# A change to a kernel

A Trainium2 kernel in raw Bass. Each change is traced through the code before it is run; then its result is given, and at the end why.

## The inputs

The reference program's inputs, by name, type and shape:

~~~text
x: float32 [12500, 128]
src: int32 [212500]
dst: int32 [212500]
edge_type_8: int32 [212500]
L0_gnn_w1: float32 [8, 128, 128]
L0_gnn_sl1: float32 [128, 128]
L0_gnn_b1: float32 [128]
L0_gnn_w2: float32 [8, 128, 128]
L0_gnn_sl2: float32 [128, 128]
L0_gnn_b2: float32 [128]
L1_gnn_W1: float32 [128, 128]
L1_gnn_b1: float32 [128]
L1_gnn_W2: float32 [128, 128]
L1_gnn_b2: float32 [128]
~~~

## The kernel

This version passes the check below. Parts that the changes do not touch are left out, as marked.

~~~python
import concourse.bass as bass
from concourse import mybir
from contextlib import ExitStack
F32 = mybir.dt.float32
I32 = mybir.dt.int32
BF16 = mybir.dt.bfloat16
ALU = mybir.AluOpType
ACT = mybir.ActivationFunctionType
AX = mybir.AxisListType
P = 128
D = 128
N = 12500
E = 212500
NREL = 8
EPS = 1e-5
KG = 7
GN = 64
TN = 16
TK = TN * NREL
RING = 8
PAIR = 2
PR = RING // PAIR
PT = PAIR * KG
BUFS = 2
UN = RING * KG
TB = 119
NTB = 14
NT = TB * NTB
# ... lines 29 to 39 stand in the diff
LASTN = N - (NCH - 1) * CH
LASTB = -(-LASTN // P)
NB = (NCH - 1) * CB + LASTB
NPAD = NB * P
assert LASTB == 2
ACC = NPAD + GN
NODE_BITS = 5
NODES = 1 << NODE_BITS
COLS = GN // NODES + 1
SPOTS = COLS * NODES
# ... lines 50 to 54 left out
class Chain:
    def __init__(self, eng, sem, base):
        self.eng, self.sem, self.base, self.n = eng, sem, base, 0
    def then(self, ins):
        ins.then_inc(self.sem, 1)
        self.n += 1
        self.eng.wait_ge(self.sem, self.base + self.n)
def gate(eng, passed):
    eng.sem_inc(passed, 1)
def bc_last(ap, n):
    return ap.unsqueeze(len(ap.shape)).broadcast_to([*ap.shape, n])
def build(nc, x, src, dst, rel, w1, sl1, b1, w2, sl2, b2, gw1, gb1, gw2, gb2, out):
    with ExitStack() as top:
        def sb(name, shape, dt=F32):
            return top.enter_context(nc.sbuf_tensor(name, shape, dt))
# ... lines 70 to 74 left out
        c.W = [sb("w1s", [P, NREL, D]), sb("w2s", [P, NREL, D])]
# ... lines 76 to 80 left out
        c.zeros_bf = sb("zeros_bf", [P, P], BF16)
        c.zeros = c.zeros_bf[:, 0:1].broadcast_to([P, CH])
        c.one_bf = sb("one_bf", [P, 1], BF16)
        c.eps = sb("eps", [P, 1])
        c.src_i = sb("src_i", [P, NT + UN], I32)
        c.node = sb("node", [P, NT])
        c.relf = sb("relf", [P, NT])
        c.lo_b = sb("lo_b", [P, NT])
# ... lines 89 to 95 stand in the diff
        c.found = sb("found", [NODES, DEG_COLS + COLS])
        c.spread = sb("spread", [NODES, SPREAD])
        c.deg = sb("deg", [P, NB])
        c.dinv = sb("dinv", [P, NB])
        c.acc = sb("acc", [P, ACC])
# ... lines 101 to 103 left out
        c.psum = [top.enter_context(nc.psum_tensor(f"bank{i}", [P, CH], F32)) for i in range(8)]
# ... lines 105 to 123 left out
class Blocks:
    def __init__(self, nc, ctx):
        def sb(name, shape, dt=F32):
            return ctx.enter_context(nc.sbuf_tensor(f"b_{name}", shape, dt))
        self.spot = sb("spot", [P, NT])
        self.gs_low, self.gs_block, self.gb_i = sb("gs_low", [P, NG], I32), sb("gs_block", [P, NG]), sb("gb_i", [1, NG], I32)
class Prologue:
    def __init__(self, nc, ctx, c, edges, loads, tile_lo_d, tile_hi_d):
        def sb(name, shape, dt=F32):
            return ctx.enter_context(nc.sbuf_tensor(f"p_{name}", shape, dt))
        def sem(name):
            return ctx.enter_context(nc.semaphore(f"p_{name}"))
        self.nc, self.c, self.edges, self.loads = nc, c, edges, loads
        self.tile_lo_d, self.tile_hi_d = tile_lo_d, tile_hi_d
        w = NTB * P
        part = [c.acc[0:TB, i * w:(i + 1) * w] for i in range(6)]
        by_block = lambda ap: ap.rearrange("p (j e) -> p j e", e=P)
        self.raw = [by_block(part[i].bitcast(I32)) for i in range(3)]
        self.rawf = [by_block(part[3 + i]) for i in range(3)]
        assert 6 * w <= ACC and NG % 2 == 0
        self.tlo, self.thi, self.tspan = sb("tlo", [TB, NTB]), sb("thi", [TB, NTB]), sb("tspan", [TB, NTB])
        self.pairs = NG // 2
        self.glo7, self.ghi7 = sb("glo7", [self.pairs, 2, KG]), sb("ghi7", [self.pairs, 2, KG])
        self.glo2, self.ghi2 = sb("glo2", [self.pairs, 2]), sb("ghi2", [self.pairs, 2])
        self.widest = sb("widest", [TB, 2])
        assert self.pairs == TB
        self.sp, self.spi = sb("sp", [1, 8]), sb("spi", [1, 2], I32)
        self.ilo, self.done, self.ends = sb("ilo", [P, IT]), sb("done", [P, IT]), sb("ends", [P, 1])
        self.iota_sb = sb("iota_sb", [P, TK])
        self.count, self.above = sb("count", [P, IT]), sb("above", [P, 1])
        (self.padded, self.consts, self.ident0, self.weights_in, self.dst_f, self.other_f, self.tiles, self.turned,
         self.placed, self.src_placed, self.tile_out, self.group_in, self.lo_in, self.steps, self.widest_ready,
         self.turned2, self.zeroed, self.ready, self.iota_in, self.iota_out) = (
            sem(n) for n in ("padded", "consts", "ident0", "weights_in", "dst_f", "other_f", "tiles", "turned",
# ... lines 158 to 164 stand in the diff
        before = (NTB - 1) * TB
        sync.wait_ge(self.padded, 3)
        for a, r, done in zip(self.edges, self.raw, self.raw_in):
            sync.dma_start(r[:, 0:NTB - 1, :], a[0:before * P].rearrange("(j p e) -> p j e", j=NTB - 1, p=TB)
# ... lines 169 to 174 left out
        for to, of in ((self.tile_lo_d, self.tlo), (self.tile_hi_d, self.thi)):
# ... lines 176 to 179 left out
        for to, of in ((self.glo7, self.tile_lo_d), (self.ghi7, self.tile_hi_d)):
            sync.dma_start(to[:, :, :], of.rearrange("(p g k) -> p g k", g=2, k=KG)).then_inc(self.group_in, 16)
        for to, of in self.loads:
            sync.dma_start(to[:], of).then_inc(self.weights_in, 16)
# ... lines 184 to 200 left out
    def pe(self, pe):
        c = self.c
        pe.wait_ge(self.consts, self.CONSTS)
        n = 0
        for a in range(3):
# ... lines 206 to 209 left out
            for j0 in range(0, NTB, 4):
                if n >= 8:
                    pe.wait_ge(self.placed, n - 7)
                for j in range(j0, min(j0 + 4, NTB)):
                    mm = pe.transpose(c.psum[n % 8][:, (j - j0) * TB:(j - j0 + 1) * TB], self.rawf[a][:, j, :],
                                      c.ident[0:TB, 0:TB])
                mm.then_inc(self.turned, 1)
# ... lines 217 to 220 left out
        for a in range(2):
            mm = pe.transpose(c.psum[6][0:1, a * P:a * P + TB], self.widest[:, a:a + 1], c.ident[0:TB, 0:TB])
        mm.then_inc(self.turned2, 1)
# ... lines 224 to 229 left out
    def act(self, act, first):
# ... lines 231 to 240 left out
        act.wait_ge(self.consts, self.CONSTS)
        zero(act, c, c.found[:, :]).then_inc(self.zeroed, 1)
        act.wait_ge(self.turned, 3 * self.BANKS)
        act.wait_ge(self.tiles, 2)
        zero(act, c, c.acc[:, :]).then_inc(self.zeroed, 1)
        act.wait_ge(self.ready, 1)
        act.wait_ge(self.src_placed, self.BANKS)
    def dve(self, dve):
# ... lines 249 to 255 stand in the diff
        dve.tensor_copy(self.rawf[0], self.raw[0]).then_inc(self.dst_f, 1)
        dve.wait_ge(self.dst_f, 1)
        dve.tensor_reduce(self.tlo[:, :], self.rawf[0], AX.X, ALU.min).then_inc(self.tiles, 1)
        dve.tensor_reduce(self.thi[:, :], self.rawf[0], AX.X, ALU.max).then_inc(self.tiles, 1)
        for a, to in ((0, c.node), (2, c.relf)):
            for m in range(self.BANKS):
                dve.wait_ge(self.turned, a * self.BANKS + m + 1)
                self.place(dve.tensor_copy, to, a, m).then_inc(self.placed, 1)
        ch = Chain(dve, self.steps, 0)
# ... lines 265 to 273 left out
        dve.tensor_reduce(self.widest[:, 1:2], self.ghi2[:, :], AX.X, ALU.max).then_inc(self.widest_ready, 1)
        ch.then(dve.tensor_reduce(self.ilo[:, :], c.glo[:, 0:IT * RING].rearrange("p (i h) -> p i h", h=RING), AX.X,
                                  ALU.min))
        dve.wait_ge(self.consts, self.CONSTS)
        ch.then(dve.scalar_tensor_tensor(self.done[:, :], self.ilo[:, :], self.above[:, 0:1], self.count[:, :],
                                         ALU.is_lt, ALU.mult))
        dve.tensor_reduce(self.ends[:, :], self.done[:, :], AX.X, ALU.max).then_inc(self.widest_ready, 1)
        dve.wait_ge(self.placed, 2 * self.BANKS)
# ... lines 282 to 286 left out
        sp, spi = self.sp, self.spi
        dve.wait_ge(self.turned2, 2)
        dve.tensor_copy(c.ends_i[0:1, 1:1 + NCH], c.psum[7][0:1, 0:NCH]).then_inc(self.consts, 1)
# ... lines 290 to 293 left out
        ch.then(dve.tensor_copy(sp[:, 2:3], spi[:, 1:2]))
        ch.then(dve.tensor_scalar(sp[:, 3:4], sp[:, 2:3], 1.0, None, ALU.add))
        ch.then(dve.tensor_scalar(sp[:, 4:5], sp[:, 0:1], float(TN), None, ALU.is_ge))
        ch.then(dve.tensor_scalar(sp[:, 5:6], sp[:, 1:2], float(GN), None, ALU.is_ge))
        ch.then(dve.tensor_tensor(sp[:, 4:5], sp[:, 4:5], sp[:, 5:6], ALU.max))
# ... lines 299 to 306 stand in the diff
        dve.wait_ge(self.src_placed, self.BANKS)
        dve.wait_ge(self.iota_out, 1)
        dve.sem_inc(self.ready, 1)
def by_group(a):
    return a[:, :].rearrange("p (g k) -> p g k", k=KG)
def zero(act, c, ap):
    return act.copy(ap, c.zeros_bf[0:ap.shape[0], 0:1].broadcast_to([*ap.shape]))
def window_columns(dve, c, ch, gs, start, t2):
# ... lines 315 to 322 stand in the diff
    b = c.blocks
    ch.then(dve.tensor_copy(b.gs_low[:, :], gs[:, :]))
    ch.then(dve.tensor_scalar(b.gs_low[:, :], b.gs_low[:, :], NODES - 1, None, ALU.bitwise_and))
    ch.then(dve.tensor_copy(b.gs_block[:, :], b.gs_low[:, :]))
    ch.then(dve.tensor_tensor(b.gs_block[:, :], gs[:, :], b.gs_block[:, :], ALU.subtract))
    ch.then(dve.tensor_scalar(b.gb_i[:, :], b.gs_block[0:1, :], 1.0 / NODES, float(DEG_COLS), ALU.mult, ALU.min))
    ch.then(dve.tensor_tensor(by_group(b.spot), by_group(c.node), bc_last(b.gs_block[:, :], KG), ALU.subtract))
def windows(dve, c, ch):
    t1, t2 = c.t
# ... lines 332 to 357 left out
class Chunk:
    def __init__(self, q, k, m, s=0, b=CB):
        self.k, self.m, self.s, self.b, self.n = k, m, s, b, b * P
        self.last = s == 1
        self.i = q if self.last else q * (NCH - 1) + k
        self.free = m + 1 - s
        self.cols = bass.ds(k * CH, self.n)
        self.blocks = bass.ds(k * CB, b)
# ... lines 366 to 368 left out
def by_chunk(eng, c, q, iteration, early, late):
# ... lines 370 to 377 left out
    with eng.Fori(0, NCH - 2) as k:
        m = eng.snap(q * NCH + k)
        reach(k)
        late(eng, [Chunk(q, k, m)], [Chunk(q, k + 1, m + 1)])
    two = last_two(q)
# ... lines 383 to 392 stand in the diff
            return ctx.enter_context(nc.semaphore(f"{tag}_{name}"))
# ... lines 394 to 401 stand in the diff
    def start(self, pe):
        pe.sem_inc(self.summed, self.incs * PR)
    def pairs_summed(self, q, i, p):
        return q * (self.incs * NGP) + (i * (self.incs * PR) + self.incs * (p + 1))
    def cols(self, p):
        return self.idx[:, p * PT:(p + 1) * PT]
    def first(self, act):
        for p in range(PR):
            act.copy(self.cols(p), self.c.src_i[:, p * PT:(p + 1) * PT]).then_inc(self.idx_ready, 1)
    def take(self, act, p, q, i):
        act.wait_ge(self.idx_ready, (q * (IT + 1) + i - 1) * PR + p + 1)
        act.wait_ge(self.summed, self.pairs_summed(q, i, p))
        act.copy(self.cols(p), self.c.src_i[:, bass.ds(i * UN + p * PT, PT)]).then_inc(self.idx_ready, 1)
    def again(self, act, q):
# ... lines 416 to 431 stand in the diff
            iteration(q, IT, LEFT)
        pool.sem_inc(self.cleared, 1)
        one_round(0)
        if ready is not None:
            pool.wait_ge(ready, 1)
            gate(pool, self.c.passed)
        rounds = rounds_of(pool, self.c, self.which, self.most)
        with pool.If(rounds > 1):
# ... lines 440 to 453 stand in the diff
    def sem(name):
        return ctx.enter_context(nc.semaphore(f"{tag}_{name}"))
    most = 4 * (N // GN + 1) + 1
    g = Gathers(nc, ctx, c, tag, table, 0, most, PAIR)
    summed = g.summed
    S = sb("S", [P, BUFS, PT, TK])
    agg = sb("agg", [P, RING, GN, NREL])
    c.t = [S[:, :, :, :].rearrange("p b k n -> p (b k n)")[:, 0:NT],
# ... lines 462 to 468 stand in the diff
    added = sem("added")
    counted = sem("counted")
    tallied = sem("tallied")
    tables = sem("tables")
# ... lines 473 to 479 stand in the diff
        if prologue:
            prologue.sync(sync)
        tail.sync(sync, rounds_of(sync, c, 0, most))
    @block.scalar
    def _(act):
        if prologue:
            prologue.act(act, g.first)
        else:
            g.first(act)
            zero(act, c, c.acc[:, :]).then_inc(zeroed, 1)
# ... lines 490 to 504 stand in the diff
        tail.end_act(act, rounds)
    @block.gpsimd
    def _(pool):
        if prologue:
# ... lines 509 to 511 left out
    def _(pe):
        g.start(pe)
        pe.sem_inc(mixed, 1)
        tail.start_pe(pe)
        if prologue:
            prologue.pe(pe)
        rounds = rounds_of(pe, c, 0, most)
        with pe.Fori(0, rounds) as q:
# ... lines 520 to 532 stand in the diff
                        pe.wait_ge(agg_out, n + (h + 1))
                        pe.matmul(agg_ps[j][:, :], c.zeros_bf[:, :], c.zeros, start=True, stop=False,
                                  skip_group_check=True)
                        if j == 0:
                            pe.wait_ge(hot_ready, np + (p + 1))
                            if counts:
                                pe.wait_ge(tallied, np + (p + 1))
                                for of in range(PAIR):
# ... lines 541 to 562 stand in the diff
        dve.sem_inc(added, 1)
        dve.sem_inc(agg_out, BUFS)
        dve.sem_inc(tallied, 1)
        if prologue:
# ... lines 567 to 575 left out
        def one_hot(p, q, i, ch):
            b = p % BUFS
            at = bass.ds(i * UN + p * PT, PT)
            dve.wait_ge(summed, g.pairs_summed(q, i, p - BUFS + PR))
            if counts:
# ... lines 581 to 597 stand in the diff
                gate(dve, c.passed)
            dve.end_ifs()
            dve.sem_inc(tables, 1)
            ch = Chain(dve, steps, q * round_steps)
            for p in range(BUFS):
# ... lines 603 to 641 stand in the diff
    tag = "r3"
    def sb(name, shape, dt=F32):
        return ctx.enter_context(nc.sbuf_tensor(f"{tag}_{name}", shape, dt))
    def sem(name):
        return ctx.enter_context(nc.semaphore(f"{tag}_{name}"))
# ... lines 647 to 649 left out
    S = sb("S", [P, BUFS, PT, GN])
    hot_ready = sem("hot_ready")
    added = sem("added")
    steps, table_steps, setup, zeroed = sem("steps"), sem("table_steps"), sem("setup"), sem("zeroed")
# ... lines 654 to 657 left out
        tail.sync(sync, rounds_of(sync, c, 1, most))
    @block.scalar
    def _(act):
        g.first(act)
# ... lines 662 to 669 stand in the diff
            g.again(act, q)
        tail.end_act(act, rounds)
    @block.gpsimd
# ... lines 673 to 675 left out
    def _(pe):
        g.start(pe)
        rounds = rounds_of(pe, c, 1, most)
# ... lines 679 to 696 stand in the diff
    def _(dve):
        dve.sem_inc(added, BUFS)
        tail.start_dve(dve)
# ... lines 700 to 702 left out
        def one_hot(p, q, i):
            dve.wait_ge(summed, g.pairs_summed(q, i, p - BUFS + PR))
            dve.tensor_tensor(
                S[:, p % BUFS, :, :], c.iota[:, 0:GN].unsqueeze(1).broadcast_to([P, PT, GN]),
                bc_last(c.key[:, bass.ds(i * UN + p * PT, PT)], GN), ALU.is_equal).then_inc(hot_ready, 1)
        per_table = 4
        with dve.Fori(0, rounds) as q:
# ... lines 710 to 712 left out
            ch.then(dve.tensor_tensor(by_group(c.key), by_group(c.node), bc_last(c.gs[:, :], KG), ALU.subtract))
            ch.then(dve.tensor_scalar(c.step_g[:, :], c.step_g[:, :], float(GN), None, ALU.add))
            assert ch.n == per_table
            for p in range(BUFS):
# ... lines 717 to 738 stand in the diff
        tail.end_dve(dve)
def rows(table, ch):
    return table[ch.cols, :].rearrange("(p a) f -> p a f", a=ch.b)
def rows_of_all(table, tile, ch):
# ... lines 743 to 746 left out
def load_rows(eng, to, table, ch, landed):
    if table.shape[0] == N:
        of, to = rows_of_all(table, to, ch)
        eng.dma_start(to, of).then_inc(landed, 16)
    else:
        eng.dma_start(to[:, :, :], rows(table, ch)).then_inc(landed, 16)
def rows_in(ch, tables=1):
    return (ch.i + 1) * (16 * tables)
def prefetched(sync, rounds, load, stores, settle):
    def store(*chunks):
        for one in stores:
            for ch in chunks:
                one(ch)
    with sync.Fori(0, rounds) as q:
# ... lines 761 to 766 left out
        two = last_two(q)
        before = Chunk(q, NCH - 3, q * NCH + (NCH - 3))
        for ch in two:
# ... lines 770 to 776 stand in the diff
def every(ch, a):
    return slice(a, a + ch.b * (P - 1) + 1, ch.b)
def turn_rows(pe, ch, to, of, ident):
    for a in range(ch.b):
        mm = pe.transpose(to[:, every(ch, a)], of[:, a, :], ident[:, :])
    return mm
def turn_nodes(pe, ch, to, of, ident):
    for a in range(ch.b):
        mm = pe.transpose(to[:, a * P:(a + 1) * P], of[:, every(ch, a)], ident[:, :])
    return mm
def turn_within(pe, ch, to, of, ident):
    for a in range(ch.b):
        mm = pe.transpose(to[:, a * P:(a + 1) * P], of[:, a, :], ident[:, :])
    return mm
class Sets:
    def __init__(self, nc, ctx, tag):
        self.nc, self.ctx, self.tag = nc, ctx, tag
# ... lines 794 to 799 left out
    def sb(self, name, shape):
        return self.ctx.enter_context(self.nc.sbuf_tensor(f"{self.tag}_{name}", shape, F32))
    def sem(self, name):
        return self.ctx.enter_context(self.nc.semaphore(f"{self.tag}_{name}"))
    def sems(self, name):
        return [self.sem(f"{name}{s}") for s in range(2)]
class Tail1:
    def __init__(self, nc, ctx, c, x, x1_d):
        new = Sets(nc, ctx, "d1")
        self.c, self.x, self.x1_d = c, x, x1_d
        self.xr, self.yr = new.by_rows("xr"), new.by_rows("yr")
        self.xT = self.pre = self.yT = new.by_cols("xT")
        self.x_in = new.sems("x_in")
        (self.x_turned, self.xT_done, self.selfed, self.pre_done, self.y_act, self.y_turned, self.y_done,
         self.out, self.stored, self.zeroed) = (
            new.sem(n) for n in ("x_turned", "xT_done", "selfed", "pre_done", "y_act", "y_turned", "y_done",
                                 "out", "stored", "zeroed"))
        last = c.psum[7][:, 0:LASTB * P]
        self.PT = self.PS = [c.psum[6], last]
        self.PO = [c.psum[4], last]
    def sync(self, sync, rounds):
# ... lines 821 to 823 left out
        def load(ch):
            sync.wait_ge(self.x_turned, ch.free)
            load_rows(sync, self.xr[ch.s], self.x, ch, self.x_in[ch.s])
        def store(ch):
            sync.wait_ge(self.y_done, ch.m + 2)
            sync.dma_start(rows(self.x1_d, ch), self.yr[ch.s][:, :, :]).then_inc(self.out, 16)
        def settle(ch, chunks=1):
# ... lines 831 to 833 left out
    def pe_early(self, pe, chunks):
        for ch in chunks:
            pe.wait_ge(self.x_in[ch.s], rows_in(ch))
            turn_rows(pe, ch, self.PT[ch.s], self.xr[ch.s], self.c.ident).then_inc(self.x_turned, 1)
        for ch in chunks:
# ... lines 839 to 842 left out
        for ch in chunks:
# ... lines 844 to 847 left out
    def act_early(self, act, chunks):
        for ch in chunks:
            act.wait_ge(self.x_turned, ch.m + 2)
            act.copy(self.xT[ch.s][:, :], self.PT[ch.s][:, :]).then_inc(self.xT_done, 1)
    def act_late(self, act, chunks, ahead):
        for ch in chunks:
# ... lines 854 to 869 left out
        for ch in chunks:
# ... lines 871 to 873 left out
        for ch in chunks:
# ... lines 875 to 879 left out
class Tail2:
    def __init__(self, nc, ctx, c, x, x1_d, z_d, feat_d, h_d):
        new = Sets(nc, ctx, "d2")
        self.c, self.x, self.x1_d, self.z_d, self.feat_d, self.h_d = c, x, x1_d, z_d, feat_d, h_d
        self.x1r, self.xr, self.rr, self.zr, self.fp, self.fr, self.hr = (
            new.by_rows(n) for n in ("x1r", "xr", "rr", "zr", "fp", "fr", "hr"))
        self.xT, self.pre, self.yT, self.zT = (new.by_cols(n) for n in ("xT", "pre", "yT", "zT"))
        self.st, self.mv = new.per_row("st", 6), new.per_row("mv", 2)
        self.sd, self.rstd = new.per_row("sd", 1), new.per_row("rstd", 1)
        self.x1_in, self.x_in = new.sems("x1_in"), new.sems("x_in")
        (self.x_turned, self.xT_done, self.selfed, self.pre_done, self.y_act, self.y_turned,
         self.res_done, self.var_done, self.sd_done, self.z_done, self.z_turned, self.zT_done, self.f_mm, self.f_pre, self.f_done,
         self.h_done, self.out, self.stored, self.steps, self.zeroed) = (
            new.sem(n) for n in ("x_turned", "xT_done", "selfed", "pre_done", "y_act", "y_turned",
                                 "res_done", "var_done", "sd_done", "z_done", "z_turned", "zT_done", "f_mm", "f_pre", "f_done",
                                 "h_done", "out", "stored", "steps", "zeroed"))
        self.spread, self.degs, self.roots, self.dinvs = (new.sem(n) for n in ("spread", "degs", "roots", "dinvs"))
        self.PD = c.psum[7][:, LASTB * P:LASTB * P + NB]
        last = c.psum[7][:, 0:LASTB * P]
        self.PT = self.PS = [c.psum[6], last]
        self.PO = self.PF = [c.psum[4], last]
        self.PZ = [c.psum[5], last]
    def sync(self, sync, rounds):
# ... lines 903 to 906 left out
        def load(ch):
            sync.wait_ge(self.x_turned, ch.free)
            load_rows(sync, self.x1r[ch.s], self.x1_d, ch, self.x1_in[ch.s])
            sync.wait_ge(self.res_done, ch.free)
            load_rows(sync, self.xr[ch.s], self.x, ch, self.x_in[ch.s])
# ... lines 912 to 920 left out
        def settle(ch, chunks=1):
# ... lines 922 to 924 left out
    def pe_early(self, pe, chunks):
        c = self.c
        for ch in chunks:
            pe.wait_ge(self.x1_in[ch.s], rows_in(ch))
            turn_rows(pe, ch, self.PT[ch.s], self.x1r[ch.s], c.ident).then_inc(self.x_turned, 1)
        for ch in chunks:
# ... lines 931 to 933 left out
    def pe_late(self, pe, chunks, ahead):
        c = self.c
        for ch in chunks:
# ... lines 937 to 940 left out
        for ch in chunks:
            pe.wait_ge(self.z_done, ch.m + 1)
            turn_within(pe, ch, self.PZ[ch.s], self.zr[ch.s], c.ident).then_inc(self.z_turned, 1)
        for ch in chunks:
            pe.wait_ge(self.zT_done, ch.m + 1)
            for a in range(ch.b):
                mm = pe.matmul(self.PF[ch.s][:, a * D:(a + 1) * D], self.zT[ch.s][:, a * P:(a + 1) * P], c.GW[0][:, :],
# ... lines 948 to 950 left out
        for ch in chunks:
# ... lines 952 to 954 left out
        for ch in chunks:
# ... lines 956 to 959 left out
        for ch in chunks:
# ... lines 961 to 963 left out
        for ch in chunks:
            act.wait_ge(self.z_turned, ch.m + 1)
            act.copy(self.zT[ch.s][:, :], self.PZ[ch.s][:, :]).then_inc(self.zT_done, 1)
        for ch in chunks:
# ... lines 968 to 970 left out
    def start_pe(self, pe):
        c = self.c
        for first, chunks, b in ((0, NCH - 1, CB), (NCH - 1, 1, LASTB)):
            per = b * P // NODES
            for a in range(b):
                at = first * CB + a
                to = self.PD[:, at:at + b * (chunks - 1) + 1:b]
                for j in range(per):
                    x, y = SPREAD0 - j * NODES + a, first * (CH // NODES) + j
                    mm = pe.matmul(to, c.spread[:, x:x + b * (P - 1) + 1:b],
# ... lines 981 to 996 left out
    def dve_late(self, dve, chunks, ahead):
        c = self.c
        for ch in chunks:
# ... lines 1000 to 1002 left out
        for ch in chunks:
# ... lines 1004 to 1007 left out
        steps = Chain(dve, self.steps, chunks[0].m * 4)
        for ch in chunks:
# ... lines 1010 to 1012 left out
        for ch in chunks:
# ... lines 1014 to 1018 left out
        for ch in chunks:
# ... lines 1020 to 1022 left out
        for ch in chunks:
# ... lines 1024 to 1030 left out
class Tail3:
    def __init__(self, nc, ctx, c, z_d, feat_d, out):
        new = Sets(nc, ctx, "d3")
        self.c, self.z_d, self.feat_d, self.result = c, z_d, feat_d, out
        self.fr, self.zr, self.ag, self.ur, self.rr, self.r2, self.o = (
            new.by_rows(n) for n in ("fr", "zr", "ag", "ur", "rr", "r2", "o"))
        self.aT, self.uT = new.by_cols("aT"), new.by_cols("uT")
        self.st, self.mv = new.per_row("st", 6), new.per_row("mv", 2)
        self.sd, self.rstd = new.per_row("sd", 1), new.per_row("rstd", 1)
        self.in_ = new.sems("in")
        (self.whole, self.aT_done, self.a_turned, self.u_done, self.u_turned, self.uT_done, self.v_mm,
         self.v_done, self.var_done, self.sd_done, self.o_done, self.out, self.stored, self.steps) = (
            new.sem(n) for n in ("whole", "aT_done", "a_turned", "u_done", "u_turned", "uT_done", "v_mm", "v_done",
                                 "var_done", "sd_done", "o_done", "out", "stored", "steps"))
        last = LASTB * P
        self.PA = self.PV = [c.psum[4], c.psum[6][:, 0:last]]
        self.PU = [c.psum[5], c.psum[7][:, 0:last]]
    def sync(self, sync, rounds):
        sync.sem_inc(self.v_done, 1)
        sync.sem_inc(self.stored, 1)
        def load(ch):
            sync.wait_ge(self.v_done, ch.free)
            load_rows(sync, self.fr[ch.s], self.feat_d, ch, self.in_[ch.s])
            load_rows(sync, self.zr[ch.s], self.z_d, ch, self.in_[ch.s])
        def store(ch):
            sync.wait_ge(self.o_done, ch.m + 1)
            o = self.o[ch.s]
            to, of = rows_of_all(self.result, o, ch)
            sync.dma_start(to, of).then_inc(self.out, 16)
        def settle(ch, chunks=1):
# ... lines 1061 to 1065 left out
    def pe_late(self, pe, chunks, ahead):
        c = self.c
        for ch in chunks:
# ... lines 1069 to 1071 left out
        for ch in chunks:
            pe.wait_ge(self.u_done, ch.m + 1)
            turn_within(pe, ch, self.PU[ch.s], self.ur[ch.s], c.ident).then_inc(self.u_turned, 1)
        for ch in chunks:
            pe.wait_ge(self.uT_done, ch.m + 1)
            for a in range(ch.b):
                mm = pe.matmul(self.PV[ch.s][:, a * D:(a + 1) * D], self.uT[ch.s][:, a * P:(a + 1) * P], c.GW[1][:, :],
# ... lines 1079 to 1083 left out
        for ch in chunks:
            act.wait_ge(self.whole, ch.m + 1)
            act.copy(self.aT[ch.s][:, :], self.c.acc[:, ch.cols]).then_inc(self.aT_done, 1)
        for ch in chunks:
            act.wait_ge(self.u_turned, ch.m + 1)
            act.copy(self.uT[ch.s][:, :], self.PU[ch.s][:, :]).then_inc(self.uT_done, 1)
        for ch in chunks:
# ... lines 1091 to 1099 left out
    def dve_late(self, dve, chunks, ahead):
        c = self.c
        dve.sem_inc(self.whole, len(chunks))
        steps = Chain(dve, self.steps, chunks[0].m * 6)
        for ch in chunks:
# ... lines 1105 to 1110 left out
        for ch in chunks:
# ... lines 1112 to 1114 left out
        for ch in chunks:
# ... lines 1116 to 1120 left out
        for ch in chunks:
# ... lines 1122 to 1129 left out
def stats(dve, steps, passed, r, st, mv, b):
    for a in range(b):
        ins = dve.bn_stats(st[:, a, :], r[:, a, :])
    steps.then(ins)
    gate(dve, passed)
    for a in range(b):
        ins = dve.bn_aggr(mv[:, a, :], st[:, a, :])
    steps.then(ins)
def normed(dve, steps, r, mv, rstd, z, b):
    for a in range(b):
        ins = dve.tensor_scalar(z[:, a, :], r[:, a, :], mv[:, a, 0:1], rstd[:, a, :], ALU.subtract, ALU.mult)
# ... lines 1141 to 1158 left out
~~~

## The check

Each version is built for the chip and then run in the instruction-level simulator with its race detector on. The run must end, and the outputs must be finite and agree with the reference within bounds. A version can fail by a data race, a semaphore race, a deadlock, NaN or inf, wrong values, a read of memory that it has not written, or a refusal by the build. The simulator fills memory that was never written with NaN and refuses most reads of bytes that still belong to an earlier tile. The race detector takes semaphore waits and drains, with what follows from them, as order. Queue order serves between TensorE's matmuls and transposes, except in the row-tile case below; on another engine it does not order a compute instruction's write after an earlier compute instruction's read, whatever the distance. It also counts as data races, when nothing orders them, two engines on one PSUM bank and 32-partition quadrant, reads included; two matmuls from different row tiles of one tiling mode into one bank and quadrant; and two Pool instructions in which different Q7 cores both read or both write the same 16 partitions, the cores being counted from each operand's start partition. A wait on an engine's compute instruction covers its earlier compute instructions. Most reads of SBUF or PSUM bytes last written under another tensor's name are refused, padding included.

## Change 1, to the kernel above

~~~diff
--- before.py
+++ after.py
@@ -29,11 +29,20 @@
 NG = NT // KG
 IT = NG // RING
 TILES = -(-E // P)
-FULL = [KG] * RING
-LEFT = [min(KG, TILES - g * KG) for g in range(IT * RING, NG)]
+class Part:
+    def __init__(self, at, tiles):
+        self.at, self.tiles, self.groups = at, tiles, len(tiles)
+        self.pairs = range(at, at + len(tiles) // PAIR)
+    def of(self, h):
+        return self.tiles[h - self.at * PAIR]
+FULL = Part(0, [KG] * RING)
+LEFT = Part(0, [min(KG, TILES - g * KG) for g in range(IT * RING, NG)])
+LEFT_PARTS = [Part(0, LEFT.tiles[:PAIR]), Part(1, LEFT.tiles[PAIR:])]
+ENDS = len(LEFT.pairs)
 NGP = NG // PAIR
-assert NT % KG == 0 and min(LEFT) > 0 and NG % PAIR == 0 and RING % PAIR == 0 and PR % BUFS == 0
-assert len(LEFT) % PAIR == 0 and PAIR * BUFS <= len(LEFT) < RING and PAIR == BUFS
+OFFS = 16
+assert NT % KG == 0 and min(LEFT.tiles) > 0 and NG % PAIR == 0 and RING % PAIR == 0 and PR % BUFS == 0
+assert LEFT.groups % PAIR == 0 and BUFS < ENDS < PR and PAIR == BUFS and PT <= OFFS
 CH = 512
 CB = CH // P
 NCH = -(-N // CH)
@@ -89,7 +98,7 @@
         c.glo = sb("glo", [P, NG])
         c.key = sb("key", [P, NT])
         c.gs = sb("gs", [P, NG])
-        c.off_i = sb("off_i", [1, NG, KG], I32)
+        c.off_i = sb("off_i", [1, NGP, OFFS], I32)
         c.gs_i = sb("gs_i", [1, NG], I32)
         c.gs8 = sb("gs8", [1, NG])
         c.step_t, c.step_g, c.carry = sb("step_t", [P, 1]), sb("step_g", [P, 1]), sb("carry", [P, 1])
@@ -158,7 +167,7 @@
                              "placed", "src_placed", "tile_out", "group_in", "lo_in", "steps", "widest_ready",
                              "turned2", "zeroed", "ready", "iota_in", "iota_out"))
         self.raw_in = [sem(f"raw_in{n}") for n in range(3)]
-    CONSTS = 11
+    CONSTS = 12
     BANKS = -(-NTB // 4)
     def sync(self, sync):
         full = E // P
@@ -249,7 +258,7 @@
         c = self.c
         for r, pad in zip(self.raw, (N, 0, 0)):
             dve.memset(r[:, NTB - 1, :], pad).then_inc(self.padded, 1)
-        for ap, value in ((c.zeros_bf[:, :], 0.0), (c.one_bf[:, :], 1.0), (c.eps[:, :], EPS),
+        for ap, value in ((c.zeros_bf[:, :], 0.0), (c.one_bf[:, :], 1.0), (c.off_i[:, :, :], 0), (c.eps[:, :], EPS),
                           (c.src_i[:, NT:], 0), (c.ends_i[:, 0:1], 0), (c.step_t[:, :], 0.0), (c.step_g[:, :], 0.0)):
             dve.memset(ap, value).then_inc(self.consts, 1)
         dve.wait_ge(self.raw_in[0], 48)
@@ -299,8 +308,12 @@
         ch.then(dve.tensor_scalar(sp[:, 5:6], sp[:, 3:4], float(GN // TN), -1.0, ALU.mult, ALU.add))
         ch.then(dve.tensor_tensor(sp[:, 5:6], sp[:, 5:6], sp[:, 4:5], ALU.mult))
         ch.then(dve.tensor_scalar(sp[:, 2:3], sp[:, 5:6], 1.0, None, ALU.add))
-        ch.then(dve.tensor_reduce(sp[:, 6:7], c.glo[0:1, IT * RING:], AX.X, ALU.min))
-        ch.then(dve.tensor_scalar(sp[:, 6:7], sp[:, 6:7], float((NCH - 2) * CH), None, ALU.is_lt))
+        for at, part in enumerate(LEFT_PARTS):
+            first = IT * RING + part.at * PAIR
+            ch.then(dve.tensor_reduce(sp[:, 6 + at:7 + at], c.glo[0:1, first:first + part.groups], AX.X, ALU.min))
+            ch.then(dve.tensor_scalar(sp[:, 6 + at:7 + at], sp[:, 6 + at:7 + at], float((NCH - 2 + at) * CH), None,
+                                      ALU.is_lt))
+        ch.then(dve.tensor_tensor(sp[:, 6:7], sp[:, 6:7], sp[:, 7:8], ALU.max))
         ch.then(dve.tensor_scalar(c.rounds_i[:, :], sp[0:1, 2:4], sp[0:1, 6:7], None, ALU.add))
         dve.wait_ge(self.consts, self.CONSTS + 1)
         dve.wait_ge(self.weights_in, 16 * len(self.loads))
@@ -315,8 +328,11 @@
     gsb = bc_last(gs[:, :], KG)
     ch.then(dve.scalar_tensor_tensor(by_group(t2), gsb, float(GN - TN), by_group(start), ALU.add, ALU.min))
     ch.then(dve.tensor_scalar(c.gs8[:, :], gs[0:1, :], float(NREL), None, ALU.mult))
-    ch.then(dve.scalar_tensor_tensor(c.off_i[:, :, :], by_group(t2)[0:1, :, :], float(NREL), bc_last(c.gs8[:, :], KG),
-                                     ALU.mult, ALU.subtract))
+    by_pair = lambda ap: ap.rearrange("o (p j) -> o p j", j=PAIR)
+    ch.then(dve.scalar_tensor_tensor(
+        c.off_i[:, :, 0:PT].rearrange("o p (j k) -> o p j k", k=KG),
+        t2[0:1, :].rearrange("o (p j k) -> o p j k", j=PAIR, k=KG), float(NREL),
+        bc_last(by_pair(c.gs8[:, :]), KG), ALU.mult, ALU.subtract))
     ch.then(dve.tensor_scalar(c.gs_i[:, :], gs[0:1, :], float(NPAD), None, ALU.min))
     ch.then(dve.tensor_tensor(t2[:, :], c.node[:, :], t2[:, :], ALU.subtract))
 def node_blocks(dve, c, ch, gs):
@@ -383,10 +399,14 @@
     early(eng, two[1:])
     reach(NCH - 2)
     reach(NCH - 1)
-    iteration(IT, LEFT)
-    late(eng, two, [])
+    for part, chunk in zip(LEFT_PARTS, two):
+        iteration(IT, part)
+        late(eng, [chunk], [])
 def rounds_of(eng, c, which, most):
     return eng.value_load(c.rounds_i[0:1, which:which + 1], min_val=1, max_val=most)
+def halves(part, h):
+    tiles = part.of(h)
+    return (tiles + 1) // 2 if part is not FULL and h >= (ENDS - 1) * PAIR else tiles
 class Gathers:
     def __init__(self, nc, ctx, c, tag, table, which, most, incs):
         def sem(name):
@@ -394,8 +414,8 @@
         self.c, self.table, self.which, self.most, self.incs = c, table, which, most, incs
         self.rows = ctx.enter_context(nc.sbuf_tensor(f"{tag}_rows", [P, UN, D], F32))
         self.idx = ctx.enter_context(nc.sbuf_tensor(f"{tag}_idx", [P, UN], I32))
-        self.landed = [sem(f"landed{h}") for h in range(RING)]
-        assert [s.num - self.landed[0].num for s in self.landed] == list(range(RING))
+        self.landed = [sem(f"landed{h}") for h in range(RING + PAIR)]
+        assert [s.num - self.landed[0].num for s in self.landed] == list(range(RING + PAIR))
         self.cleared = sem("cleared")
         self.idx_ready = sem("idx_ready")
         self.summed = sem("summed")
@@ -416,16 +436,17 @@
         for p in range(PR):
             self.take(act, p, q + 1, 0)
     def run(self, pool, ready):
-        def iteration(q, i, tiles):
-            for p in range(len(tiles) // PAIR):
+        def iteration(q, i, part):
+            for p in part.pairs:
                 pool.wait_ge(self.idx_ready, (q * (IT + 1) + i) * PR + p + 1)
                 gate(pool, self.c.passed)
                 for h in range(p * PAIR, (p + 1) * PAIR):
-                    for s in range(h * KG, h * KG + tiles[h]):
+                    for k in range(part.of(h)):
+                        s, slot = h * KG + k, h if k < halves(part, h) else RING + h % PAIR
                         pool.indirect_dma_start(
                             out=self.rows[:, s, :], out_offset=None, in_=self.table[:, :],
                             in_offset=bass.IndirectOffsetOnAxis(ap=self.idx[:, s:s + 1], axis=0)
-                        ).then_inc(self.landed[h], 16)
+                        ).then_inc(self.landed[slot], 16)
         def one_round(q):
             with pool.Fori(0, IT) as i:
                 iteration(q, i, FULL)
@@ -440,14 +461,18 @@
             with pool.Fori(1, rounds) as q:
                 pool.wait_ge(self.summed, q * (self.incs * NGP) + self.incs * PR)
                 gate(pool, self.c.passed)
-                landed = range(self.landed[0].num, self.landed[0].num + RING)
+                landed = range(self.landed[0].num, self.landed[0].num + len(self.landed))
                 pool.dma_reset(landed)
                 pool.sem_clear(landed)
                 pool.sem_inc(self.cleared, 1)
                 one_round(q)
         pool.end_ifs()
-    def wait_rows(self, pe, h, i, tiles):
-        pe.wait_ge(self.landed[h], (i * KG + tiles[h]) * 16)
+    def wait_rows(self, pe, part, h, i, k):
+        tiles, half = part.of(h), halves(part, h)
+        if k == 0:
+            pe.wait_ge(self.landed[h], (i * KG + half) * 16)
+        elif k == half:
+            pe.wait_ge(self.landed[RING + h % PAIR], (tiles - half) * 16)
 def relational_sum(nc, ctx, c, tag, table, W, tail, prologue):
     def sb(name, shape, dt=F32):
         return ctx.enter_context(nc.sbuf_tensor(f"{tag}_{name}", shape, dt))
@@ -462,7 +487,7 @@
            agg[:, :, :, :].rearrange("p h n r -> p (h n r)")[:, 0:NT]]
     counts = prologue is not None
     hot = sb("hot", [P, BUFS, PT, SPOTS], BF16) if counts else None
-    part = sb("part", [P, BUFS, PAIR, SPOTS], BF16) if counts else None
+    placed = sb("placed", [P, BUFS, PAIR, SPOTS], BF16) if counts else None
     hot_ready = sem("hot_ready")
     agg_out = sem("agg_out")
     mixed = sem("mixed")
@@ -473,7 +498,7 @@
     steps, table_steps, setup = sem("steps"), sem("table_steps"), sem("setup")
     zeroed, zeros = (prologue.zeroed, 2) if prologue else (sem("zeroed"), 1)
     agg_ps, mix_ps, cnt_ps = c.psum[0:2], c.psum[2], c.psum[5][0:NODES, 0:PAIR * COLS]
-    NIT = IT + 1
+    NIT = IT + ENDS
     block = ctx.enter_context(nc.Block())
     @block.sync
     def _(sync):
@@ -490,15 +515,15 @@
         tail.start_act(act)
         rounds = rounds_of(act, c, 0, most)
         with act.Fori(0, rounds) as q:
-            def iteration(i, tiles):
+            def iteration(i, part):
                 n = act.snap(q * NG + i * RING)
                 act.wait_ge(mixed, q * NIT + i + 1)
                 gate(act, c.passed)
-                for h in range(len(tiles)):
+                for h in range(part.at * PAIR, part.at * PAIR + part.groups):
                     act.wait_ge(summed, n + (h + 1 + RING))
                     act.copy(agg[:, h, :, :], agg_ps[h % BUFS][:, :].rearrange("p (n r) -> p n r", r=NREL)
                              ).then_inc(agg_out, 1)
-                    if tiles is FULL and h % PAIR == PAIR - 1:
+                    if part is FULL and h % PAIR == PAIR - 1:
                         g.take(act, h // PAIR, q, i + 1)
             by_chunk(act, c, q, iteration, tail.act_early, tail.act_late)
             g.again(act, q)
@@ -520,13 +545,20 @@
             pe.wait_ge(tables, q + 1)
             pe.wait_ge(g.cleared, q + 1)
             gate(pe, c.passed)
-            def iteration(i, tiles):
+            def iteration(i, part):
                 n = pe.snap(q * NG + i * RING)
                 np = pe.snap(q * NGP + i * PR)
-                for p in range(len(tiles) // PAIR):
+                def mix(at, h0, groups):
+                    pe.wait_ge(agg_out, n + (h0 + groups + BUFS))
+                    pe.wait_ge(added, q * NIT + i + (at + 1))
+                    for r in range(NREL):
+                        mm = pe.matmul(mix_ps[:, 0:groups * GN], W[:, r, :], agg[:, h0:h0 + groups, :, r],
+                                       start=(r == 0), stop=(r == NREL - 1))
+                    mm.then_inc(mixed, 1)
+                for p in part.pairs:
                     pb = p % BUFS
                     _, offs = nc.values_load_multi_w_load_instructions(
-                        c.off_i[0:1, bass.ds(i * RING + p * PAIR, PAIR), :], engines=bass.OrderedEngineSet([pe.engine]),
+                        c.off_i[0:1, bass.ds(i * PR + p, 1), :], engines=bass.OrderedEngineSet([pe.engine]),
                         min_val=0, max_val=(GN - TN) * NREL, skip_runtime_bounds_check_because="clamped on the chip")
                     for j in range(PAIR):
                         h = p * PAIR + j
@@ -541,22 +573,20 @@
                                     for b in range(COLS):
                                         at = of * COLS + b
                                         mm = pe.matmul(cnt_ps[:, at:at + 1],
-                                                       part[:, pb, of, b * NODES:(b + 1) * NODES], c.one_bf[:, :],
+                                                       placed[:, pb, of, b * NODES:(b + 1) * NODES], c.one_bf[:, :],
                                                        start=True, stop=True)
                                 mm.then_inc(counted, 1)
-                        g.wait_rows(pe, h, i, tiles)
-                        for k in range(tiles[h]):
+                        tiles = part.of(h)
+                        for k in range(tiles):
+                            g.wait_rows(pe, part, h, i, k)
                             mm = pe.matmul(agg_ps[j][:, bass.ds(offs[j * KG + k], TK)], g.rows[:, h * KG + k, :],
-                                           S[:, pb, j * KG + k, :], start=False, stop=(k == tiles[h] - 1),
+                                           S[:, pb, j * KG + k, :], start=False, stop=(k == tiles - 1),
                                            skip_group_check=True)
                         mm.then_inc(summed, 1)
-                groups = len(tiles)
-                pe.wait_ge(agg_out, n + (groups + BUFS))
-                pe.wait_ge(added, q * NIT + i + 1)
-                for r in range(NREL):
-                    mm = pe.matmul(mix_ps[:, 0:groups * GN], W[:, r, :], agg[:, 0:groups, :, r],
-                                   start=(r == 0), stop=(r == NREL - 1))
-                mm.then_inc(mixed, 1)
+                    if part is not FULL:
+                        mix(p, p * PAIR, PAIR)
+                if part is FULL:
+                    mix(0, 0, RING)
             by_chunk(pe, c, q, iteration, tail.pe_early, tail.pe_late)
     @block.vector
     def _(dve):
@@ -581,17 +611,19 @@
                 ch.then(dve.tensor_tensor(hot[:, b, :, :], spots.unsqueeze(1).broadcast_to([P, PT, SPOTS]),
                                           bc_last(c.blocks.spot[:, at], SPOTS), ALU.is_equal))
                 with nc.allow_low_precision("counts of at most KG"):
-                    dve.tensor_reduce(part[:, b, :, :], hot[:, b, :, :].rearrange("p (j k) n -> p j n k", k=KG), AX.X,
+                    dve.tensor_reduce(placed[:, b, :, :], hot[:, b, :, :].rearrange("p (j k) n -> p j n k", k=KG), AX.X,
                                       ALU.add)
             dve.tensor_tensor(S[:, b, :, :], c.iota[:, :].unsqueeze(1).broadcast_to([P, PT, TK]),
                               bc_last(c.key[:, at], TK), ALU.is_equal).then_inc(hot_ready, 1)
         spots = c.iota[:, 0:SPOTS]
         first_steps = BUFS if counts else 0
-        def pass_steps(tiles):
-            pairs = len(tiles) // PAIR
-            ahead = pairs if tiles is FULL else max(pairs - BUFS, 0)
-            return (pairs + ahead if counts else 0) + len(tiles) - 1
-        round_steps = first_steps + IT * pass_steps(FULL) + pass_steps(LEFT)
+        def ahead(part, p):
+            return part is FULL or p + BUFS < ENDS
+        def part_steps(part):
+            adds = part.groups - 1 if part is FULL else len(part.pairs) * (PAIR - 1)
+            return (len(part.pairs) + sum(ahead(part, p) for p in part.pairs) if counts else 0) + adds
+        left_steps = [part_steps(part) for part in LEFT_PARTS]
+        round_steps = first_steps + IT * part_steps(FULL) + sum(left_steps)
         with dve.Fori(0, rounds) as q:
             with dve.If(rounds > 1):
                 windows(dve, c, Chain(dve, table_steps, q * window_steps(c)))
@@ -603,39 +635,45 @@
                 one_hot(p, q, 0, ch)
             dve.wait_ge(zeroed, zeros)
             gate(dve, c.passed)
-            def iteration(i, tiles):
-                n = dve.snap(q * NG + i * RING)
+            def iteration(i, part):
                 np = dve.snap(q * NGP + i * PR)
-                pairs = len(tiles) // PAIR
-                ch = Chain(dve, steps, q * round_steps + (i * pass_steps(FULL) + first_steps))
+                before = left_steps[0] if part is LEFT_PARTS[1] else 0
+                ch = Chain(dve, steps, q * round_steps + (i * part_steps(FULL) + (first_steps + before)))
                 def load(table, most):
                     _, values = nc.values_load_multi_w_load_instructions(
-                        table[0:1, bass.ds(i * RING, len(tiles))], engines=bass.OrderedEngineSet([dve.engine]),
+                        table[0:1, bass.ds(i * RING + part.at * PAIR, part.groups)],
+                        engines=bass.OrderedEngineSet([dve.engine]),
                         min_val=0, max_val=most, skip_runtime_bounds_check_because="clamped on the chip")
                     return values
+                def add(at, starts):
+                    dve.wait_ge(mixed, q * NIT + i + (at + 2))
+                    for j, start in enumerate(starts):
+                        window = c.acc[:, bass.ds(start, GN)]
+                        ins = dve.tensor_tensor(window, window, mix_ps[:, j * GN:(j + 1) * GN], ALU.add)
+                        if j < len(starts) - 1:
+                            ch.then(ins)
+                    ins.then_inc(added, 1)
+                    dve.wait_ge(added, q * NIT + i + (at + 2))
                 blocks_at = load(c.blocks.gb_i, DEG_COLS) if counts else None
-                for p in range(pairs):
+                starts = load(c.gs_i, NPAD) if part is not FULL else None
+                for p in part.pairs:
+                    first = (p - part.at) * PAIR
                     if counts:
                         dve.wait_ge(counted, np + (p + 1))
                         for j in range(PAIR):
-                            window = c.found[:, bass.ds(blocks_at[p * PAIR + j], COLS)]
+                            window = c.found[:, bass.ds(blocks_at[first + j], COLS)]
                             ins = dve.tensor_tensor(window, window, cnt_ps[:, j * COLS:(j + 1) * COLS], ALU.add)
                             if j < PAIR - 1:
                                 ch.then(ins)
                         ins.then_inc(tallied, 1)
-                    if tiles is FULL or p + BUFS < pairs:
+                    if ahead(part, p):
                         one_hot((p + BUFS) % PR, q, i + (p + BUFS) // PR, ch)
-                starts = load(c.gs_i, NPAD)
-                dve.wait_ge(mixed, q * NIT + i + 2)
-                for j, start in enumerate(starts):
-                    window = c.acc[:, bass.ds(start, GN)]
-                    ins = dve.tensor_tensor(window, window, mix_ps[:, j * GN:(j + 1) * GN], ALU.add)
-                    if j < len(starts) - 1:
-                        ch.then(ins)
-                ins.then_inc(added, 1)
-                dve.wait_ge(added, q * NIT + i + 2)
+                    if part is not FULL:
+                        add(p, starts[first:first + PAIR])
+                if part is FULL:
+                    add(0, load(c.gs_i, NPAD))
                 gate(dve, c.passed)
-                assert ch.n == pass_steps(tiles)
+                assert ch.n == part_steps(part)
             by_chunk(dve, c, q, iteration, tail.dve_early, tail.dve_late)
         tail.end_dve(dve)
 def plain_sum(nc, ctx, c, table, tail):
@@ -662,8 +700,8 @@
         zero(act, c, c.acc[:, :]).then_inc(zeroed, 1)
         rounds = rounds_of(act, c, 1, most)
         with act.Fori(0, rounds) as q:
-            def iteration(i, tiles):
-                if tiles is FULL:
+            def iteration(i, part):
+                if part is FULL:
                     for p in range(PR):
                         g.take(act, p, q, i + 1)
             by_chunk(act, c, q, iteration, tail.act_early, tail.act_late)
@@ -679,18 +717,19 @@
         with pe.Fori(0, rounds) as q:
             pe.wait_ge(g.cleared, q + 1)
             gate(pe, c.passed)
-            def iteration(i, tiles):
+            def iteration(i, part):
                 np = pe.snap(q * NGP + i * PR)
-                for p in range(len(tiles) // PAIR):
+                for p in part.pairs:
                     b = p % BUFS
                     pe.wait_ge(added, np + (p + 1))
                     pe.wait_ge(hot_ready, np + (p + 1))
                     for j in range(PAIR):
                         h = p * PAIR + j
-                        g.wait_rows(pe, h, i, tiles)
-                        for k in range(tiles[h]):
+                        tiles = part.of(h)
+                        for k in range(tiles):
+                            g.wait_rows(pe, part, h, i, k)
                             mm = pe.matmul(sum_ps[b][:, j * GN:(j + 1) * GN], g.rows[:, h * KG + k, :],
-                                           S[:, b, j * KG + k, :], start=(k == 0), stop=(k == tiles[h] - 1))
+                                           S[:, b, j * KG + k, :], start=(k == 0), stop=(k == tiles - 1))
                     mm.then_inc(summed, 1)
             by_chunk(pe, c, q, iteration, tail.pe_early, tail.pe_late)
     @block.vector
@@ -717,22 +756,22 @@
                 one_hot(p, q, 0)
             dve.wait_ge(zeroed, 1)
             gate(dve, c.passed)
-            def iteration(i, tiles):
+            def iteration(i, part):
                 np = dve.snap(q * NGP + i * PR)
-                ch = Chain(dve, steps, np * (PAIR - 1))
+                ch = Chain(dve, steps, np * (PAIR - 1) + part.at * (PAIR - 1))
                 _, starts = nc.values_load_multi_w_load_instructions(
-                    c.gs_i[0:1, bass.ds(i * RING, len(tiles))], engines=bass.OrderedEngineSet([dve.engine]),
+                    c.gs_i[0:1, bass.ds(i * RING + part.at * PAIR, part.groups)], engines=bass.OrderedEngineSet([dve.engine]),
                     min_val=0, max_val=NPAD, skip_runtime_bounds_check_because="clamped on the chip")
-                for p in range(len(tiles) // PAIR):
+                for p in part.pairs:
                     dve.wait_ge(summed, np + (p + 1 + PR))
                     for j in range(PAIR):
-                        window = c.acc[:, bass.ds(starts[p * PAIR + j], GN)]
+                        window = c.acc[:, bass.ds(starts[(p - part.at) * PAIR + j], GN)]
                         ins = dve.tensor_tensor(window, window, sum_ps[p % BUFS][:, j * GN:(j + 1) * GN], ALU.add)
                         if j < PAIR - 1:
                             ch.then(ins)
                     ins.then_inc(added, 1)
                     dve.wait_ge(added, np + (p + 1 + BUFS))
-                    if tiles is FULL or p + BUFS < len(tiles) // PAIR:
+                    if part is FULL or p + BUFS < ENDS:
                         one_hot((p + BUFS) % PR, q, i + (p + BUFS) // PR)
                 gate(dve, c.passed)
             by_chunk(dve, c, q, iteration, tail.dve_early, tail.dve_late)
@@ -770,7 +809,8 @@
             load(ch)
         store(before)
         settle(before)
-        store(*two)
+        for ch in two:
+            store(ch)
         settle(two[1], 2)
 def blocks(ap):
     return ap.rearrange("p (a f) -> p a f", f=D)
~~~

### Trace

1. Diff in order.
 - Constants: `Part`, `FULL`, `LEFT`, `LEFT_PARTS`, `ENDS`, `OFFS`.
 - `off_i` becomes [1, NGP, 16]; a memset of it is added; `CONSTS` goes from 11 to 12.
 - `sp`: two minima, columns 6 and 7, and a max.
 - `window_columns`: `off_i` written in pair form.
 - `by_chunk`: the leftover iteration is split, with one `late` after each part.
 - `Gathers`: `halves`, ten `landed` semaphores, `wait_rows` per k.
 - `relational_sum`: rename `placed`, `NIT = IT + ENDS`, `mix` and `add` per leftover pair, new step counts.
 - `plain_sum`: indices by part.
 - `prefetched`: the last stores are made chunk by chunk.

2. Constants. NT = 1666, NG = 238, IT = 29, TILES = 1661. LEFT.tiles = [7,7,7,7,7,2], since 1661-1624 = 37. ENDS = 3. Part 0 holds pair 0 (h = 0,1). Part 1 has at = 1, pairs 1 and 2 (h = 2..5), and `of(h)` reads tiles[h-2], so of(5) = 2. The asserts give 2 < 3 < 4 and 14 <= 16. They hold.

3. `off_i`. Who writes columns 14 and 15? Only `(c.off_i[:, :, :], 0)` does, and the load reads all 16. The memset list has eight entries instead of seven, which matches CONSTS 11 to 12. PE waits on `consts` at `CONSTS` in the prologue and on `tables` later, so the pad is written before the load. Later layers keep the same tensor and name. Pair index: FULL reaches 28*4+3 = 115 and leftovers 29*4+2 = 118, inside 119. `offs[j * KG + k]` reaches 13. Growth is 7616-6664 = 952 bytes; the total cannot be formed from the printed lines.

4. The operands in `window_columns`: out is [1,119,2,7] with steps 16, 7, 1. `t2` has 1666 = 119*2*7 elements, and `gs8` is broadcast to the same shape. As written, before dims merge, each has three free dims. The Trainium skill's page on DVE scalar operands describes a layout of three 3-D patterns, and the SBUF page says that partitions are carried apart from the step/count pairs, so three free dims fit such a layout. That this instruction uses it is not stated; a small doubt stays. The number of `ch.then` calls is unchanged.

5. `sp` is [1,8], so columns 6 and 7 exist. Part 0 reads glo 232..233 against 23*512 = 11776; part 1 reads 234..237 against 12288. Each stage waits through `ch.then`. The max lands in column 6, which `rounds_i` adds.

6. Row semaphores. For h = 4, `halves` gives 4: landed[4] receives 4 more and landed[8] receives 3. For h = 5 it gives 1: landed[5] gets 1 and landed[9] gets 1. PE waits landed[4] at (203+4)*16 at k = 0, and landed[8] at 48 at k = 4; for h = 5 it waits (203+1)*16, then landed[9] at 16 at k = 1. Each wait needs every increment issued so far on that semaphore, so no partial fill can pass it. For FULL, k never equals half = 7. Pool uses `LEFT` and PE `LEFT_PARTS`; both give the same `of` and `halves`. Are 8 and 9 cleared between rounds? `range(..., ... + len(self.landed))` covers them, after `summed` shows all the matmuls that followed those waits, and PE re-enters behind `cleared`.

7. Mix handshakes in round q = 0. `mixed` and `added` start at 1, and after 29 FULL iterations both are 30.
 - Pair 0: `mix(0, 0, 2)` waits agg_out >= 232+4 (two initial, 234 copies) and added >= 30. It makes mixed 31; `add(0)` waits 31 and makes added 31.
 - Pair 1: mix waits agg_out >= 232+2+2+2 = 238 and added >= 31; mixed 32; add waits 29+3 = 32.
 - Pair 2: added >= 32; mixed 33; add waits 33.
 The next round begins at 32+1 = 33, which agrees with NIT = 32. `mix_ps` in bank 2 is never written while DVE reads it.

8. ACT waits only mixed >= 30 for part 1. Does it overwrite `agg` that mix 0 still reads? Mix 0 reads h 0..1 and part 1 writes 2..5, last read by mix 28. Disjoint. The next round waits 33.

9. One-hots. Part 0 has `ahead` true for p = 0 and makes pair 2, waiting summed >= 29*8+10 = 242 = 8+232+2. PE gives that increment before it waits in `mix(0)`. Pairs 0 and 1 came from iteration 28. `hot_ready` and `tallied` match np+(p+1). No cycle: PE pair, ACT copy, PE mix, DVE add.

10. Steps. FULL is 4+4+7 = 15. With counts, part 0 is tally 1, one-hot 1, add 1 = 3; part 1 is 2+0+2 = 4, base 3 further on. Without counts they are 1 and 2. The assert at the end agrees.

11. `plain_sum`: chain base np+1 for part 1, one step per pair. `gs_i` slice 234..237 is indexed by (p-1)*2+j. PE waits added np+(p+1) against two initial, and DVE waits summed np+p+5. All are met in order.

12. Chunk 23, columns 11776..12287, is now finished after part 0. Can part 1 still write it? Group 234 starts at edge 209664, about node 12333 at 17 edges per node if destinations are spread evenly, while the limit is 12288. A smaller `glo` adds a round, so the last round's values would be whole. The reads of chunk 23, such as Tail3's `act.copy(self.aT[ch.s][:, :], self.c.acc[:, ch.cols])`, then touch other columns. If group 234 started below 12288, that copy still could not meet a DVE add of part 1: DVE's `late` for chunk 23 comes first and waits `a_turned`, which PE raises after `aT_done`.

13. Separate `late` calls. All three engines take part 0, chunk 23, part 1, chunk 24 in this order. Chain bases `chunks[0].m * 4` and `* 6` already serve single chunks in the Fori. `whole` rises by 1 twice instead of by 2, and ACT waits m+1. Banks: leftovers use 0, 1, 2, `iota`'s bank 3 and, for counts, 5. Tail1 uses 4, 6, 7; Tail2 uses 5 only where there are no counts. Some bodies of `late` are left out.

14. `prefetched`: the stores of chunk 23 now all come before those of chunk 24, which suits engines that finish 23 first. `settle(before)` has already passed, and `settle(two[1], 2)` counts the same DMAs. Stores in the old nested order would have held back chunk 23's later tensors only.

15. Weighing. No fault is found. The riskiest new access is the tail's read of `acc` for chunk 23 before the adds of part 1; it closes by the new test `float((NCH - 2 + at) * CH)` for the values and by the waits in DVE's `late` for chunk 23 for the race. Remaining doubts are the 16-value load, the three-dim operand and the left-out tail lines. The forecast is a pass.

Verdict before the run: it passes the check (chance of passing: 83 in 100).

### Result

The version passed the check. It also gave the right result on a Trainium2 chip.

## Why change 1 passed

A near version failed with a semaphore race:

~~~text
SemaphoreRace: PE (I-12648) waits for semaphore $140 r1_landed4 >= 3264, which can be met by Pool (I-1073) (incremented it to 3264) and also by Pool (I-1091) (incremented it to 3360): on hardware the wait may pass after either.
~~~

From that version to this one:

~~~diff
--- before.py
+++ after.py
@@ -405,4 +405,7 @@
 def rounds_of(eng, c, which, most):
     return eng.value_load(c.rounds_i[0:1, which:which + 1], min_val=1, max_val=most)
+def halves(part, h):
+    tiles = part.of(h)
+    return (tiles + 1) // 2 if part is not FULL and h >= (ENDS - 1) * PAIR else tiles
 class Gathers:
     def __init__(self, nc, ctx, c, tag, table, which, most, incs):
@@ -412,6 +415,6 @@
         self.rows = ctx.enter_context(nc.sbuf_tensor(f"{tag}_rows", [P, UN, D], F32))
         self.idx = ctx.enter_context(nc.sbuf_tensor(f"{tag}_idx", [P, UN], I32))
-        self.landed = [sem(f"landed{h}") for h in range(RING)]
-        assert [s.num - self.landed[0].num for s in self.landed] == list(range(RING))
+        self.landed = [sem(f"landed{h}") for h in range(RING + PAIR)]
+        assert [s.num - self.landed[0].num for s in self.landed] == list(range(RING + PAIR))
         self.cleared = sem("cleared")
         self.idx_ready = sem("idx_ready")
@@ -439,9 +442,10 @@
                 gate(pool, self.c.passed)
                 for h in range(p * PAIR, (p + 1) * PAIR):
-                    for s in range(h * KG, h * KG + part.of(h)):
+                    for k in range(part.of(h)):
+                        s, slot = h * KG + k, h if k < halves(part, h) else RING + h % PAIR
                         pool.indirect_dma_start(
                             out=self.rows[:, s, :], out_offset=None, in_=self.table[:, :],
                             in_offset=bass.IndirectOffsetOnAxis(ap=self.idx[:, s:s + 1], axis=0)
-                        ).then_inc(self.landed[h], 16)
+                        ).then_inc(self.landed[slot], 16)
         def one_round(q):
             with pool.Fori(0, IT) as i:
@@ -458,5 +462,5 @@
                 pool.wait_ge(self.summed, q * (self.incs * NGP) + self.incs * PR)
                 gate(pool, self.c.passed)
-                landed = range(self.landed[0].num, self.landed[0].num + RING)
+                landed = range(self.landed[0].num, self.landed[0].num + len(self.landed))
                 pool.dma_reset(landed)
                 pool.sem_clear(landed)
@@ -464,8 +468,10 @@
                 one_round(q)
         pool.end_ifs()
-    def wait_rows(self, pe, h, i, tiles):
-        pe.wait_ge(self.landed[h], (i * KG + tiles) * 16)
-    def by_tile(self, part, h):
-        return part is LEFT_PARTS[-1] and h >= (ENDS - 1) * PAIR
+    def wait_rows(self, pe, part, h, i, k):
+        tiles, half = part.of(h), halves(part, h)
+        if k == 0:
+            pe.wait_ge(self.landed[h], (i * KG + half) * 16)
+        elif k == half:
+            pe.wait_ge(self.landed[RING + h % PAIR], (tiles - half) * 16)
 def relational_sum(nc, ctx, c, tag, table, W, tail, prologue):
     def sb(name, shape, dt=F32):
@@ -572,9 +578,6 @@
                                 mm.then_inc(counted, 1)
                         tiles = part.of(h)
-                        if not g.by_tile(part, h):
-                            g.wait_rows(pe, h, i, tiles)
                         for k in range(tiles):
-                            if g.by_tile(part, h):
-                                g.wait_rows(pe, h, i, k + 1)
+                            g.wait_rows(pe, part, h, i, k)
                             mm = pe.matmul(agg_ps[j][:, bass.ds(offs[j * KG + k], TK)], g.rows[:, h * KG + k, :],
                                            S[:, pb, j * KG + k, :], start=False, stop=(k == tiles - 1),
@@ -724,9 +727,6 @@
                         h = p * PAIR + j
                         tiles = part.of(h)
-                        if not g.by_tile(part, h):
-                            g.wait_rows(pe, h, i, tiles)
                         for k in range(tiles):
-                            if g.by_tile(part, h):
-                                g.wait_rows(pe, h, i, k + 1)
+                            g.wait_rows(pe, part, h, i, k)
                             mm = pe.matmul(sum_ps[b][:, j * GN:(j + 1) * GN], g.rows[:, h * KG + k, :],
                                            S[:, b, j * KG + k, :], start=(k == 0), stop=(k == tiles - 1))
~~~

The easiest place to break is how PE learns that the rows of the last leftover pair have landed, `h` = 4 and 5.

The near version kept all increments of a group on `landed[h]` and, for `h` = 4 and 5, waited tile by tile. For `h` = 4 its first such wait is (29·7 + 1)·16 = 3264, while Pool issues seven gathers that carry the semaphore on to 210·16 = 3360. The message names exactly that wait, and the increments of I-1073 to 3264 and I-1091 to 3360.

The deciding rule is in the Trainium skill's DMA page: a DMA's 16 counts come from engines that finish independently, so where DMAs in flight share a semaphore, a later DMA's early counts can satisfy a wait for an earlier one. The message enforces it.

Here `halves` sends four gathers of `h` = 4 to `landed[4]` and three to `landed[8]`. `wait_rows` asks for 207·16 = 3312 and then 48. For `h` = 5 it asks for 204·16 = 3264, then 16 on `landed[9]`. Each value is the full total issued on its semaphore, so no partial set of completions can meet it. `len(self.landed)` extends the reset and clear between rounds to the two new semaphores.

The trace in hindsight. The forecast was right. Step 6 decided it: it recounted the waits for `h` = 4 and 5 and saw that each needs every increment issued on its semaphore, which is the property the near version lacked. The pass settles for this input the doubts of step 4 (the operand with three free dims) and step 15 (the 16-value load); the chip run gave the right result too. Step 12 rested in part on a guess, an even spread of destinations; nothing printed shows a run with an input whose group 234 starts below 12288. Steps 13 and 14 leaned on left-out lines of the `late` bodies and of `settle`.

To carry over. When a wait on a group of DMAs is made finer, check that each wait value equals the total of all increments that can have been issued on that semaphore by then, leaving out those ordered after the increments that the wait counts; otherwise give each part its own semaphore and include it in the clear between rounds.
